# A change to a kernel

A Trainium2 kernel in Tile for eight cores. Each change is traced through the code before it is run; then its result is given, and at the end why.

## The inputs

From the reference program:

~~~python
kernel_name = 'mk_adj_ffn_d1_adj_256_b60fc5'
~~~

The reference program's inputs, by name, type and shape, before any split over the cores:

~~~text
x: bfloat16 [4096, 256]
adj: bfloat16 [4096, 4096]
L0_gnn_neigh_W: bfloat16 [256, 256]
L0_gnn_lin_W: bfloat16 [256, 512]
L0_ffn_ln1_w: bfloat16 [256]
L0_ffn_ln2_w: bfloat16 [256]
L0_ffn_wq: bfloat16 [256, 256]
L0_ffn_wk: bfloat16 [128, 256]
L0_ffn_wv: bfloat16 [128, 256]
L0_ffn_wo: bfloat16 [256, 256]
L0_ffn_router_w: bfloat16 [8, 256]
L0_ffn_w1: bfloat16 [8, 682, 256]
L0_ffn_w2: bfloat16 [8, 256, 682]
L0_ffn_w3: bfloat16 [8, 682, 256]
~~~

## The kernel

This version passes the check below. Parts that the changes do not touch are left out, as marked.

~~~python
import numpy as np
import ml_dtypes
import concourse.bass as bass
import concourse.tile as tile
from concourse import mybir
BF = mybir.dt.bfloat16
F32 = mybir.dt.float32
ACTF = mybir.ActivationFunctionType
ALU = mybir.AluOpType
AX = mybir.AxisListType
N = 4096
C = 256
L = 512
NT = 32
NE = 8
HID = 682
NH6 = 6
HSZ = [128, 128, 128, 128, 128, 42]
HP = 768
W1O = 0
W3O = 2 * HP
W2O = 4 * HP
WSZ = 4 * HP + NH6 * C
CAP = 192
NW = 12
GROUPS = [list(range(8))]
def input_shard_spec():
    ax = ("core_a", "core_b", "hbm")
    return {
        "L0_ffn_w1": (ax, None, None),
        "L0_ffn_w2": (ax, None, None),
        "L0_ffn_w3": (ax, None, None),
    }
# ... lines 34 to 62 left out
def kernel(tc, ins, outs):
# ... lines 64 to 71 left out
    ET = mybir.EngineType
    ENG = {ET.PE, ET.Activation, ET.DVE, ET.Pool, ET.SP}
    from contextlib import ExitStack
    es = ExitStack()
    with es:
        const = es.enter_context(tc.sbuf_pool(name="const", bufs=1))
        keep = es.enter_context(tc.sbuf_pool(name="keep", bufs=1))
        ones_bf = const.tile([128, 1], BF, name="ones_bf")
        mhalf = const.tile([128, 8], F32, name="mhalf")
        mask01 = const.tile([128, 16], BF, name="mask01")
        rope = const.tile([128, 2 * L], BF, name="rope")
        cst = const.tile([128, 584], BF, name="cst")
        ident = cst[:, 328:456]
        ones128 = const.tile([128, 128], BF, name="ones128")
        ln1c = const.tile([128, 2], F32, name="ln1c")
        ln2c = const.tile([128, 2], F32, name="ln2c")
        ln1b = const.tile([128, 2], BF, name="ln1b")
        ln2b = const.tile([128, 2], BF, name="ln2b")
        vaug = keep.tile([128, NT, 2, 66], BF, name="vaug")
        pdiag = keep.tile([128, 4, 2, 2, 2, 128], BF, name="pdiag")
        flag = keep.tile([128, 1], mybir.dt.int32, name="flag")
        wpack = keep.tile([128, WSZ], BF, name="wpack")
        kT = keep.tile([128, 16, NT], BF, name="kT")
        vT = keep.tile([128, 16, NT], BF, name="vT")
        kall = keep.tile([128, 128, NT], BF, name="kall")
        vall = keep.tile([128, 128, NT], BF, name="vall")
        qT = keep.tile([128, 2, L], BF, name="qT")
        x1 = keep.tile([128, 4, C], F32, name="x1")
        ures = keep.tile([128, 4, C], F32, name="ures")
        MT = keep.tile([128, 2, C], BF, name="MT")
        L1T = keep.tile([128, 2, C], BF, name="L1T")
        wq2 = keep.tile([128, 2, 2, 2, 2, 64], BF, name="wq2")
        wk2 = keep.tile([128, 2, 2, 2, 64], BF, name="wk2")
        wvT = keep.tile([128, 2, 128], BF, name="wvT")
        woT = keep.tile([128, 2, C], BF, name="woT")
        rtT = keep.tile([128, 2, NE], BF, name="rtT")
        def rsqrt_(outt, var, eps, w):
            t = small.tile([128, w], F32, name="rs_t", bufs=3)
            nc.vector.tensor_scalar(out=t[:], in0=var, scalar1=eps, scalar2=None, op0=ALU.add)
            nc.gpsimd.tensor_tensor(out=outt, in0=t[:], in1=mhalf[:, 0:w], op=ALU.pow)
        pa = ExitStack()
        with pa:
# ... lines 114 to 118 left out
            xs = big.tile([128, NT, C], BF, name="xs")
            xa = big.tile([128, NT, C + 2], BF, name="xa")
            adjT = [big.tile([128, 4, 512], BF, name=f"adjT{g}") for g in range(8)]
            aggn = big.tile([128, 4, C], BF, name="aggn")
            w1n = big.tile([128, NH6, C], BF, name="w1n")
            w3n = big.tile([128, NH6, C], BF, name="w3n")
            w2n = big.tile([128, 2, HID], BF, name="w2n")
            nWn = big.tile([128, 2, C], BF, name="nWn")
            linn = big.tile([128, 2, 2 * C], BF, name="linn")
            wqn = big.tile([128, 2, C], BF, name="wqn")
            wkn = big.tile([128, C], BF, name="wkn")
            wvn = big.tile([128, C], BF, name="wvn")
            won = big.tile([128, 2, C], BF, name="won")
            rtn = big.tile([8, C], BF, name="rtn")
            xm = big.tile([128, 4, C], BF, name="xm")
            fm = big.tile([128, 4, C], BF, name="fm")
            fmT = big.tile([128, 2, L], BF, name="fmT")
            xz = big.tile([128, 4, C], F32, name="xz")
            aggT = big.tile([128, 2, L], BF, name="aggT")
            l2T = big.tile([128, 2, C], BF, name="l2T")
            h_bf = big.tile([128, 4, C], BF, name="h_bf")
            hT = big.tile([128, 2, L], BF, name="hT")
# ... lines 141 to 146 left out
            def load_x(g, e):
                e.dma_start(out=xs[:, 4 * g:4 * g + 4, :], in_=x_r[:, 4 * g:4 * g + 4, :])
            def load_T(g):
                nc.sync.dma_start_transpose(
                    out=adjT[g][:], in_=adj_r[bass.ds(pid, 1), :, 512 * g:512 * (g + 1)].rearrange("o l k -> (o l) k"))
# ... lines 152 to 157 left out
            pre = small.tile([128, 1], F32, name="pre")
# ... lines 159 to 196 left out
            P = nc.gpsimd
            def ln_stats(src):
                n = len(src)
                st = small.tile([128, 4, 6], F32, name="st")
                mv = small.tile([128, 4, 2], F32, name="mv")
                ve = small.tile([128, 4], F32, name="ve")
                rs = small.tile([128, 4], F32, name="rs")
                nm = small.tile([128, 4], F32, name="nm")
# ... lines 205 to 212 left out
                return src, mv, rs, nm
            def ln_norm(stats, dst, engs):
                src, mv, rs, nm = stats
                for k in range(len(src)):
                    if engs[k] == "v":
                        nc.vector.tensor_scalar(out=dst[k], in0=src[k], scalar1=mv[:, k, 0:1], scalar2=rs[:, k:k + 1],
                                                op0=ALU.subtract, op1=ALU.mult)
                    else:
                        nc.scalar.activation(out=dst[k], in_=src[k], func=ACTF.Identity,
                                             bias=nm[:, k:k + 1], scale=rs[:, k:k + 1])
            xst = {}
            def xstats(g, ts=None):
                ts = ts or range(4 * g, 4 * g + 4)
                xst.setdefault(g, []).append((ts, ln_stats([xs[:, t, :] for t in ts])))
            def xnorm(g, engs="ssss"):
                for ts, q in xst.pop(g):
                    ln_norm(q, [xa[:, t, 0:C] for t in ts], engs)
            agg_ps = [psA.tile([128, 512], F32, name=f"agg{j}") for j in range(4)]
            def ptile():
                return psA.tile([128, 1024], BF, name="tp", bufs=2)
            def trans_multi(items, dst, eng, scale=None, view=None):
                tp = ptile()
                m_max, end = 0, 0
# ... lines 236 to 246 left out
                else:
                    nc.scalar.copy(out=dst, in_=src)
            def adj_mm(t, js):
                for j in js:
                    nc.tensor.matmul(agg_ps[j][:, 0:C + 1], lhsT=adjT[t // 4][:, t % 4, 128 * j:128 * (j + 1)],
                                     rhs=xa[:, t, 0:C + 1], start=(t == 0), stop=(t == NT - 1), skip_group_check=True)
            def safety():
                mp = psA.tile([128, 512], F32, name="mp", bufs=2)
# ... lines 255 to 259 left out
                gr = work.tile([64, 6, 64], F32, name="gr", bufs=1)
                gs = small.tile([64, 6], F32, name="gs", bufs=1)
                gm = small.tile([128, 8], F32, name="gm", bufs=1)
                of = small.tile([64, 128], F32, name="of", bufs=1)
# ... lines 264 to 267 left out
            def safety2(of, gs, gm):
                mp = psA.tile([128, 512], F32, name="mp", bufs=2)
                nc.tensor.matmul(mp[:, 0:6], lhsT=of[:], rhs=gs[:], start=True, stop=True)
                nc.vector.tensor_copy(out=gm[:, 0:6], in_=mp[:, 0:6])
                nc.vector.tensor_tensor(out=gm[:, 0:4].rearrange("p (g i) -> p g i", g=2),
                                        in0=gm[:, 0:4].rearrange("p (g i) -> p g i", g=2),
                                        in1=gm[:, 4:6].unsqueeze(2).to_broadcast([128, 2, 2]), op=ALU.mult)
                nc.vector.reduce_max(out=gm[:, 6:7], in_=gm[:, 0:4], axis=AX.X)
                nc.vector.tensor_scalar(out=gm[:, 7:8], in0=gm[:, 6:7], scalar1=(60.0 * 8.0 / C) ** 4, scalar2=None, op0=ALU.is_le)
                nc.vector.tensor_copy(out=flag[:], in_=gm[:, 7:8])
            def pair_T(src, dst, eng):
                tp = ptile()
                for cc in range(2):
                    for o in range(2):
                        nc.tensor.transpose(tp[:, 256 * cc + 128 * o:256 * cc + 128 * (o + 1)], src(o, cc), ident)
                i_ = tp[:, 0:512].rearrange("p (c h) -> p c h", c=2)
                if eng == "v":
                    nc.vector.tensor_copy(out=dst, in_=i_)
                else:
                    nc.scalar.copy(out=dst, in_=i_)
            def side(t):
# ... lines 289 to 292 left out
                if t == 21:
                    mp = psA.tile([128, 512], F32, name="mp", bufs=2)
# ... lines 295 to 302 left out
                if t in (26, 27):
                    mp = psA.tile([128, 512], F32, name="mp", bufs=2)
# ... lines 305 to 313 left out
                if t in (22, 23):
                    cc = t - 22
                    cs = slice(128 * cc, 128 * (cc + 1))
                    mp = psA.tile([128, 512], F32, name="mp", bufs=2)
# ... lines 318 to 322 left out
            def wq_T(cc):
                mp = psA.tile([128, 512], F32, name="mp", bufs=2)
                for g in range(2):
                    nc.tensor.matmul(mp[:, 256 * g:256 * (g + 1)], lhsT=wqn[:, g, 128 * cc:128 * (cc + 1)], rhs=cst[:, 328:584],
                                     start=True, stop=True)
                for g in range(2):
                    nc.scalar.activation(out=wq2[:, cc, :, :, g, :], in_=mp[:, 256 * g:256 * (g + 1)].rearrange("p (k i d) -> p k i d", k=2, i=2),
                                         func=ACTF.Copy, scale=ln1c[:, cc:cc + 1])
# ... lines 331 to 353 left out
            def pack13(wn, off, *tags):
                for cc in range(2):
                    tp = psA.tile([128, 1024], BF, name=tags[cc])
                    for h in range(NH6):
                        nc.tensor.transpose(tp[:, 128 * h:128 * h + HSZ[h]], wn[:HSZ[h], h, 128 * cc:128 * (cc + 1)], ident[:HSZ[h], :HSZ[h]])
                    nc.scalar.activation(out=wpack[:, off + cc * HP:off + cc * HP + HID], in_=tp[:, 0:HID], func=ACTF.Copy,
                                         scale=ln2c[:, cc:cc + 1])
            def z_out(j):
                rd = small.tile([128, 1], F32, name="rd")
                nc.vector.reciprocal(rd[:], agg_ps[j][:, C:C + 1])
                nc.scalar.activation(out=aggn[:, j, :], in_=agg_ps[j][:, 0:C], func=ACTF.Copy, scale=rd[:])
            def z_tr(j):
                trans_multi([(aggn[:, j, 128 * cc:128 * (cc + 1)], 128 * cc, 128, 128) for cc in range(2)],
                            aggT[:, :, 128 * j:128 * (j + 1)], "s", view=lambda v: v.rearrange("p (c t) -> p c t", c=2))
            st = small.tile([128, 4, 6], F32, name="st")
            mv = keep.tile([128, 4, 2], F32, name="mvk")
            rs = keep.tile([128, 4], F32, name="rsk")
            hs = small.tile([128, 4], F32, name="hs")
            hv = small.tile([128, 4], F32, name="hv")
            def z2(j):
                mp = psA.tile([128, 512], F32, name="mp", bufs=2)
                for cc in range(2):
                    nc.tensor.matmul(mp[:, 0:C], lhsT=aggT[:, cc, 128 * j:128 * (j + 1)], rhs=MT[:, cc, :],
                                     start=(cc == 0), stop=(cc == 1))
                nc.vector.tensor_tensor(out=x1[:, j, :], in0=mp[:, 0:C], in1=xz[:, j, :], op=ALU.add)
                nc.vector.bn_stats(out=st[:, j, :], in_=x1[:, j, :])
            def h_stats(q):
                js = slice(2 * q, 2 * q + 2)
                for j in (2 * q, 2 * q + 1):
                    nc.vector.bn_aggr(out=mv[:, j, :], in_=st[:, j, :])
                nc.vector.tensor_scalar(out=hv[:, js], in0=mv[:, js, 1], scalar1=1.0 + 1e-6, scalar2=1e-5 * 1e-6, op0=ALU.mult, op1=ALU.add)
                nc.gpsimd.tensor_tensor(out=hs[:, js], in0=hv[:, js], in1=mhalf[:, 0:2], op=ALU.pow)
            def h_out(q):
                for j in (2 * q, 2 * q + 1):
                    nc.vector.tensor_scalar(out=h_bf[:, j, :], in0=x1[:, j, :], scalar1=mv[:, j, 0:1],
                                            scalar2=hs[:, j:j + 1], op0=ALU.subtract, op1=ALU.mult)
                tp = ptile()
                for cc in range(2):
                    for k in range(2):
                        nc.tensor.transpose(tp[:, 256 * cc + 128 * k:256 * cc + 128 * (k + 1)], h_bf[:, 2 * q + k, 128 * cc:128 * (cc + 1)], ident)
                nc.scalar.copy(out=hT[:, :, 256 * q:256 * (q + 1)], in_=tp[:, 0:512].rearrange("p (c t) -> p c t", c=2))
            def k_half(q):
                ts = slice(256 * q, 256 * (q + 1))
                ks = slice(16 * q, 16 * (q + 1))
                pm = psA.tile([128, 512], F32, name="mp", bufs=2)
# ... lines 399 to 402 left out
                a = work.tile([128, 256], BF, name="ka", bufs=2)
                b = work.tile([128, 256], BF, name="kb", bufs=2)
# ... lines 405 to 408 left out
            def v_half(q):
                ts = slice(256 * q, 256 * (q + 1))
                pv = psA.tile([128, 512], F32, name="mp", bufs=2)
                for cc in range(2):
                    nc.tensor.matmul(pv[:, 0:256], lhsT=wvT[:, cc, :], rhs=hT[:, cc, ts], start=(cc == 0), stop=(cc == 1))
                nc.scalar.copy(out=vT[:, :, 16 * q:16 * (q + 1)].rearrange("p a k -> p k a"), in_=pv[:, 0:256].rearrange("p (k a) -> p k a", a=16))
            def q_rope(i):
                pm = psA.tile([128, 512], F32, name="mp", bufs=2)
                pr = psA.tile([128, 512], F32, name="mp", bufs=2)
                for kind, ps in ((0, pm), (1, pr)):
                    for cc in range(2):
                        nc.tensor.matmul(ps[:], lhsT=wq2[:, cc, kind, i].rearrange("p g d -> p (g d)"), rhs=hT[:, cc, :],
                                         start=(cc == 0), stop=(cc == 1))
                a = work.tile([128, 512], BF, name="ra", bufs=2)
                b = work.tile([128, 512], BF, name="rb", bufs=2)
                nc.vector.tensor_tensor(out=a[:], in0=pm[:], in1=rope[:, 0:L], op=ALU.mult)
                nc.vector.tensor_tensor(out=b[:], in0=pr[:], in1=rope[:, L:], op=ALU.mult)
                nc.vector.tensor_tensor(out=qT[:, i, :], in0=a[:], in1=b[:], op=ALU.add)
# ... lines 427 to 449 left out
            w2t = [psA.tile([128, 1024], BF, name=f"agg{k}") for k in range(2)]
# ... lines 451 to 462 left out
            v_half(1)
            def gather(dst, src, pat, stream):
                with tc.collective(replica_groups=GROUPS, shared_outs=[dst], sems=1) as cc_:
                    (recv,) = cc_.sems
                    inc = cc_.remote_dma_broadcast_einops(dst, src, remote_sem=recv, repeat=pat)
                    cc_.wait_inc(recv, inc, acquire=[dst])
            vd = vall[:].rearrange("p (r a) k -> p r (a k)", r=8)
            kd = kall[:].rearrange("p (r a) k -> p r (a k)", r=8)
            with tc.collective(replica_groups=GROUPS, shared_outs=[kd, vd], sems=2) as cc_:
                s1, s2 = cc_.sems
                i1 = cc_.remote_dma_broadcast_einops(kd, kT[:].rearrange("p a k -> p (a k)"), remote_sem=s1, repeat="R p f -> S p R f")
                i2 = cc_.remote_dma_broadcast_einops(vd, vT[:].rearrange("p a k -> p (a k)"), remote_sem=s2, repeat="R p f -> S p R f")
                cc_.wait_inc(s1, i1, acquire=[kd])
                cc_.wait_inc(s2, i2, acquire=[vd])
            q_rope(0)
            q_rope(1)
            safety2(*sv_[0])
            rtt = psA.tile([128, 1024], BF, name="agg2")
# ... lines 481 to 485 left out
            for cc in range(2):
                nc.scalar.activation(out=rtT[:, cc, :], in_=rtt[:, 8 * cc:8 * (cc + 1)], func=ACTF.Copy, scale=ln2c[:, cc:cc + 1])
            nc.scalar.copy(out=woT[:].rearrange("p c h -> p (c h)"), in_=w2t[1][:, 512:1024])
            wm = psA.tile([128, 512], F32, name="tp", bufs=2)
            for _ in range(6):
                nc.tensor.matmul(wm[:], lhsT=wpack[:, 0:128], rhs=wpack[:, 0:512], start=True, stop=True)
            for j in range(4):
                nc.vector.tensor_scalar(out=ures[:, j, :], in0=x1[:, j, :], scalar1=mv[:, j, 0:1],
                                        scalar2=rs[:, j:j + 1], op0=ALU.subtract, op1=ALU.mult)
        late = es.enter_context(tc.sbuf_pool(name="late", bufs=1))
        wall = late.tile([128, NE, WSZ], BF, name="wall")
        G = late.tile([128, 4, NE, CAP], BF, name="G")
        S = late.tile([128, NW, 4, 128], BF, name="S")
        sel = late.tile([128, 4, NE], BF, name="sel")
        posm = late.tile([128, 4, NE], F32, name="posm")
        cnt = late.tile([128, 1], mybir.dt.int32, name="cnt")
        fl = late.tile([128, 4, C], BF, name="fl")
        x2 = late.tile([128, 4, C], F32, name="x2")
        wts = late.tile([128, 4, NE], F32, name="wts")
        ob = late.tile([128, 4, C], BF, name="ob")
        pb = ExitStack()
        with pb:
            work = pb.enter_context(tc.sbuf_pool(name="workB", bufs=2))
            small = pb.enter_context(tc.sbuf_pool(name="smallB", bufs=2))
            psB = pb.enter_context(tc.psum_pool(name="psB", bufs=1))
            acc = [psB.tile([128, 512], F32, name=f"acc{k}") for k in range(2)]
            def acc4(j):
                return acc[j % 2][:, 0:260].rearrange("p (h d) -> p h d", h=4)
            def ptile():
                return psB.tile([128, 512], F32, name="mp", bufs=2)
            def btile():
                return psB.tile([128, 1024], BF, name="mp", bufs=2)
            def stile():
                return psB.tile([128, 2, 2, 2, 128], F32, name="s", bufs=2)
            ss, ps_, st_, fT_, lp_, xb_, gws_ = {}, {}, {}, {}, {}, {}, {}
            def v_aug(q):
                tp = btile()
                for k in range(8):
                    nc.tensor.transpose(tp[:, 128 * k:128 * (k + 1)], vall[:, :, 8 * q + k], ident)
                nc.vector.tensor_copy(out=vaug[:, 8 * q:8 * q + 8, :, 0:64], in_=tp[:].rearrange("p (k g d) -> p k g d", k=8, g=2))
            def qk(j, kind, k0):
                s = stile()
                for k in range(2):
                    d = 16 * (k0 + k - 8 * j) if kind else 0
                    for g in range(2):
                        nc.tensor.matmul(s[:, g, k, :, d:], lhsT=kall[64 * g:64 * g + 64, :, k0 + k],
                                         rhs=qT[64 * g:64 * g + 64, :, 128 * j + d:128 * (j + 1)], start=True, stop=True)
                ss[j, k0] = s
            def ex(j, kind, k0):
                s = ss.pop((j, k0))
                if not kind:
                    p = work.tile([128, 2, 2, 2, 128], BF, name="p", bufs=4)
                    nc.scalar.activation(out=p[:], in_=s[:], func=ACTF.Exp, scale=0.125)
                else:
                    d0 = k0 - 8 * j
                    p = pdiag[:, d0 // 2]
                    for k in range(2):
                        d = 16 * (d0 + k)
                        nc.scalar.activation(out=p[:, :, k, :, d:], in_=s[:, :, k, :, d:], func=ACTF.Exp, scale=0.125)
                        pm = p[:, :, k, :, d:d + 16]
                        nc.gpsimd.tensor_tensor(out=pm, in0=pm, in1=mask01[:].unsqueeze(1).unsqueeze(1).to_broadcast([128, 2, 2, 16]),
                                                op=ALU.mult)
                ps_[j, k0] = p
            def av(j, kind, k0, first, last):
                p = ps_.pop((j, k0))
                a4 = acc4(j)
                for k in range(2):
                    for g in range(2):
                        for i in range(2):
                            nc.tensor.matmul(a4[:, 2 * g + i, :], lhsT=p[:, g, k, i, :], rhs=vaug[:, k0 + k, g, 0:65],
                                             start=(first and k == 0 and g == 0 and i == 0), stop=(last and k == 1),
                                             skip_group_check=True)
            def p0(j):
                a4 = acc4(j)
                rec = small.tile([128, 4], F32, name="rec")
                yb = small.tile([128, 4, 64], BF, name="yb")
                nc.vector.reciprocal(rec[:], a4[:, :, 64])
                nc.vector.tensor_tensor(out=yb[:], in0=a4[:, :, 0:64], in1=rec[:].unsqueeze(2).to_broadcast([128, 4, 64]), op=ALU.mult)
                st_[j] = yb
            def p1(j):
                yT = small.tile([128, 2, 128], BF, name="yT")
                tp = btile()
                for cc in range(2):
                    nc.tensor.transpose(tp[:, 128 * cc:128 * (cc + 1)], st_[j][:, 2 * cc:2 * cc + 2, :].rearrange("p h d -> p (h d)"), ident)
                nc.vector.tensor_copy(out=yT[:].rearrange("p c t -> p (c t)"), in_=tp[:, 0:256])
                st_[j] = yT
            def p2(j):
                mp = ptile()
                for cc in range(2):
                    nc.tensor.matmul(mp[:, 0:C], lhsT=st_[j][:, cc, :], rhs=woT[:, cc, :], start=(cc == 0), stop=(cc == 1))
                st = small.tile([128, 6], F32, name="st")
                mv = small.tile([128, 2], F32, name="mv")
                ms = small.tile([128, 2], F32, name="ms")
                rs = small.tile([128, 1], F32, name="rs", bufs=4)
                xb_[j] = small.tile([128, C], BF, name="xb")
                nc.vector.tensor_tensor(out=xb_[j][:], in0=ures[:, j, :], in1=mp[:, 0:C], op=ALU.add)
                nc.vector.tensor_tensor(out=x2[:, j, :], in0=ures[:, j, :], in1=mp[:, 0:C], op=ALU.add)
                nc.vector.bn_stats(out=st[:], in_=x2[:, j, :])
                nc.vector.bn_aggr(out=mv[:], in_=st[:])
                nc.vector.tensor_tensor(out=ms[:, 0:1], in0=mv[:, 0:1], in1=mv[:, 0:1], op=ALU.mult)
                nc.vector.scalar_tensor_tensor(out=ms[:, 1:2], in0=mv[:, 1:2], scalar=1e-6, in1=ms[:, 0:1], op0=ALU.add, op1=ALU.add)
                nc.gpsimd.tensor_tensor(out=rs[:], in0=ms[:, 1:2], in1=mhalf[:, 0:1], op=ALU.pow)
                st_[j] = rs
            def p3(j):
                tp = btile()
                for cc in range(2):
                    nc.tensor.transpose(tp[:, 128 * cc:128 * (cc + 1)], xb_[j][:, 128 * cc:128 * (cc + 1)], ident)
                fT_[j] = small.tile([128, 2, 128], BF, name="fT")
                if j == 3:
                    nc.scalar.copy(out=fT_[j][:].rearrange("p c t -> p (c t)"), in_=tp[:, 0:256])
                else:
                    nc.vector.tensor_copy(out=fT_[j][:].rearrange("p c t -> p (c t)"), in_=tp[:, 0:256])
            def p4(j):
                lp = ptile()
                for cc in range(2):
                    nc.tensor.matmul(lp[:, 0:NE], lhsT=fT_[j][:, cc, :], rhs=rtT[:, cc, :],
                                     start=(cc == 0), stop=(cc == 1))
                lg = small.tile([128, NE], F32, name="lg")
                m8 = small.tile([128, 8], F32, name="m8")
                i8 = small.tile([128, 8], mybir.dt.uint32, name="i8")
                if_ = small.tile([128, 2], F32, name="if_")
                oh = small.tile([128, NE], F32, name="oh")
                nm = small.tile([128, 1], F32, name="nm")
                nc.vector.tensor_copy(out=lg[:], in_=lp[:, 0:NE])
                nc.vector.max(out=m8[:], in_=lg[:])
                nc.vector.max_index(out=i8[:], in_max=m8[:], in_values=lg[:])
                nc.vector.tensor_copy(out=if_[:], in_=i8[:, 0:2])
                nc.vector.tensor_scalar(out=oh[:], in0=cst[:, 320:328], scalar1=if_[:, 0:1], scalar2=None, op0=ALU.is_equal)
                nc.vector.scalar_tensor_tensor(out=sel[:, j, :], in0=cst[:, 320:328], scalar=if_[:, 1:2], in1=oh[:],
                                               op0=ALU.is_equal, op1=ALU.add)
                nc.vector.tensor_scalar(out=nm[:], in0=m8[:, 0:1], scalar1=st_[j][:, 0:1], scalar2=-1.0, op0=ALU.mult, op1=ALU.mult)
                lp_[j] = (lg, nm)
            def p5(j):
                lg, nm = lp_[j]
                ex_ = small.tile([128, NE], F32, name="ex")
                nc.scalar.activation(out=ex_[:], in_=lg[:], func=ACTF.Exp, bias=nm[:, 0:1], scale=st_[j][:, 0:1])
                lp_[j] = ex_
                pp = ptile()
                for k in range(j):
                    nc.tensor.matmul(pp[:, 0:NE], lhsT=ones128[:], rhs=sel[:, k, :], start=(k == 0), stop=False)
                nc.tensor.matmul(pp[:, 0:NE], lhsT=cst[:, 0:128], rhs=sel[:, j, :], start=(j == 0), stop=True)
                nc.vector.scalar_tensor_tensor(out=posm[:, j, :], in0=pp[:, 0:NE], scalar=1.0, in1=sel[:, j, :],
                                               op0=ALU.add, op1=ALU.mult)
            def pfl(j):
                nc.vector.tensor_scalar(out=fl[:, j, :], in0=x2[:, j, :], scalar1=st_[j][:, 0:1], scalar2=None, op0=ALU.mult)
            def build_G(j, e0, e1):
                for e in range(e0, e1):
                    nc.vector.tensor_scalar(out=G[:, j, e, :], in0=cst[:, 128:320], scalar1=posm[:, j, e:e + 1], scalar2=None,
                                            op0=ALU.is_equal)
            def pw(j):
                ex_ = lp_[j]
                Z = small.tile([128, 1], F32, name="Z")
                e2 = small.tile([128, 1], F32, name="e2")
                sx = small.tile([128, NE], F32, name="sx")
                nc.vector.reduce_sum(out=Z[:], in_=ex_[:], axis=AX.X)
                nc.vector.tensor_tensor(out=sx[:], in0=ex_[:], in1=sel[:, j, :], op=ALU.mult)
                nc.vector.reduce_sum(out=e2[:], in_=sx[:], axis=AX.X)
                nc.vector.scalar_tensor_tensor(out=e2[:], in0=Z[:], scalar=1e-9, in1=e2[:], op0=ALU.mult, op1=ALU.add)
                nc.vector.reciprocal(e2[:], e2[:])
                nc.vector.tensor_scalar(out=wts[:, j, :], in0=sx[:], scalar1=e2[:], scalar2=None, op0=ALU.mult)
            def p6(j, e0, e1, eng):
                if e0 == 0:
                    gws_[j] = small.tile([128, NE, CAP], BF, name="gw", bufs=2)
                for e in range(e0, e1):
                    eng.tensor_scalar(out=gws_[j][:, e, :], in0=cst[:, 128:320], scalar1=posm[:, j, e:e + 1],
                                      scalar2=wts[:, j, e:e + 1], op0=ALU.is_equal, op1=ALU.mult)
            def p7(j, w0, nw):
                gf = gws_[j][:].rearrange("p e s -> p (e s)")
                tp = btile()
                for w in range(nw):
                    nc.tensor.transpose(tp[:, 128 * w:128 * (w + 1)], gf[:, 128 * (w0 + w):128 * (w0 + w + 1)], ident)
                nc.vector.tensor_copy(out=S[:, w0:w0 + nw, j, :], in_=tp[:, 0:128 * nw].rearrange("p (w t) -> p w t", w=nw))
            V = nc.vector
            EARLY = [(0, lambda j: p0(j)), (2, lambda j: p1(j)), (4, lambda j: p2(j)), (7, lambda j: p3(j)), (9, lambda j: p4(j)),
                     (12, lambda j: p5(j))]
            EARLY += [(13 + n, lambda j, n=n: ((pfl(j) if n == 0 else None), build_G(j, 3 * n, min(3 * n + 3, 8)))) for n in range(3)]
            EARLY += [(16, lambda j: pw(j))]
            MORE = [(17 + n, lambda j, n=n: p6(j, 2 * n, 2 * n + 2, V)) for n in range(4)]
            MORE += [(22 + n, lambda j, n=n: p7(j, 3 * n, 3)) for n in range(4)]
            def warm(n, dst=None):
                w = psB.tile([128, 2, 512], F32, name="s", bufs=2) if dst is None else dst
                for _ in range(n):
                    nc.tensor.matmul(w[:, 0, :], lhsT=wpack[:, 0:128], rhs=wpack[:, 0:512], start=True, stop=True)
            def fast():
                D = lambda j: [(j, 1, 8 * j + k) for k in range(0, 8, 2)]
                F = lambda j: [(j, 0, k) for k in range(0, 8 * j, 2)]
                f2, f3 = F(2), F(3)
                seq = [q for pr in zip(D(0) + D(1) + D(2), F(1) + f2) for q in pr]
                for n, d in enumerate(D(3)):
                    seq += [f3[3 * n], d, f3[3 * n + 1], f3[3 * n + 2]]
                steps = []
                for n, q in enumerate(seq):
                    steps.append((q, all(r[0] != q[0] for r in seq[:n]), all(r[0] != q[0] for r in seq[n + 1:])))
                nq = len(steps)
                lag = [4 if n < 10 else 2 for n in range(nq)]
                todo, m = [], 0
                for n in range(nq + 7):
                    if n < nq:
                        qk(*steps[n][0])
                        ex(*steps[n][0])
                    if n in (3, 5):
                        v_aug((n - 3) // 2)
                    if n in (9, 12):
                        v_aug(2 + (n - 9) // 3)
                    burst = 0
                    while m < nq and m + lag[m] <= n and burst < 2:
                        q, first, last = steps[m]
                        av(*q, first, last)
                        if last and q[0] < 3:
                            todo += [(n + dn, f, q[0]) for dn, f in (EARLY + MORE if q[0] < 2 else EARLY)]
                        m, burst = m + 1, burst + 1
                    for it in [it for it in todo if it[0] <= n]:
                        it[1](it[2])
                    todo = [it for it in todo if it[0] > n]
                assert m == nq
                for it in todo:
                    it[1](it[2])
            def slow():
                for q in range(4):
                    v_aug(q)
                mb = small.tile([128, 240], F32, name="mb", bufs=1)
                mn = small.tile([128, 240], F32, name="mn", bufs=1)
                nc.vector.memset(mb[:, 0:112], 0.0)
                nc.vector.memset(mb[:, 128:240], 1.0)
                nc.vector.tensor_copy(out=mb[:, 112:128], in_=mask01[:])
                nc.vector.tensor_scalar(out=mn[:], in0=mb[:], scalar1=-1.0, scalar2=1e30, op0=ALU.add, op1=ALU.mult)
                def scores(j, kt, nm):
                    s = psB.tile([128, 2, 512], F32, name="s", bufs=2)
                    for g in range(2):
                        gs = slice(64 * g, 64 * g + 64)
                        nc.tensor.matmul(s[:, g, 0:256], lhsT=kall[gs, :, kt],
                                         rhs=qT[gs, :, 128 * j:128 * (j + 1)], start=True, stop=(nm is None))
                        if nm is not None:
                            nc.tensor.matmul(s[:, g, 0:256], lhsT=ones128[gs, :], rhs=nm[gs, :, :].rearrange("p i t -> p (i t)"),
                                             start=False, stop=True)
                    sv = s[:, :, 0:256].rearrange("p g (i t) -> p g i t", i=2)
                    if kt < 8 * j:
                        return sv
                    o = 112 - 16 * (kt - 8 * j)
                    t_ = small.tile([128, 768], F32, name="gw", bufs=2)
                    t = t_[:, 0:512].rearrange("p (g i t) -> p g i t", g=2, i=2)
                    for g in range(2):
                        nc.vector.tensor_tensor(out=t[:, g], in0=sv[:, g], in1=mb[:, o:o + 128].unsqueeze(1).to_broadcast([128, 2, 128]),
                                                op=ALU.mult)
                        nc.vector.tensor_tensor(out=t[:, g], in0=t[:, g], in1=mn[:, o:o + 128].unsqueeze(1).to_broadcast([128, 2, 128]),
                                                op=ALU.add)
                    return t
                mxm = small.tile([128, 2, 128], BF, name="mxm", bufs=1)
                nm = small.tile([128, 2, 128], BF, name="nmr", bufs=1)
                nc.vector.memset(mxm[:], 0.0)
                for j in range(4):
                    mx = small.tile([128, 4], F32, name="mx", bufs=1)
                    m1 = small.tile([128, 4], F32, name="m1", bufs=1)
                    for kt in range(8 * j + 8):
                        v = scores(j, kt, None)
                        sb = small.tile([128, 4, 128], BF, name="sb", bufs=1)
                        nc.vector.tensor_copy(out=sb[:].rearrange("p (g i) t -> p g i t", g=2), in_=v)
# ... lines 743 to 746 left out
                        if kt == 0:
                            nc.vector.tensor_copy(out=mx[:], in_=m1[:])
                        else:
                            nc.vector.tensor_tensor(out=mx[:], in0=mx[:], in1=m1[:], op=ALU.max)
                    for g in range(2):
                        nc.vector.tensor_copy(out=mxm[:, :, 64 * g], in_=mx[:, 2 * g:2 * g + 2])
                    tp = btile()
                    for i in range(2):
                        nc.tensor.transpose(tp[:, 128 * i:128 * (i + 1)], mxm[:, i, :], ident)
                    nc.vector.tensor_scalar(out=nm[:].rearrange("p i t -> p (i t)"), in0=tp[:, 0:256], scalar1=-1.0, scalar2=None, op0=ALU.mult)
                    a4 = acc4(j)
                    for kt in range(8 * j + 8):
                        v = scores(j, kt, nm)
                        p = small.tile([128, 4, 128], BF, name="sb", bufs=1)
                        nc.scalar.activation(out=p[:].rearrange("p (g i) t -> p g i t", g=2), in_=v, func=ACTF.Exp, scale=0.125)
                        for h in range(4):
                            nc.tensor.matmul(a4[:, h, :], lhsT=p[:, h, :], rhs=vaug[:, kt, h // 2, 0:65],
                                             start=(kt == 0 and h == 0), stop=(kt == 8 * j + 7), skip_group_check=True)
                    if j < 3:
                        for _, f in EARLY + (MORE if j < 2 else []):
                            f(j)
            def gath_mm(q, tiles, js):
                for cc in range(2):
                    for j in js:
                        nc.tensor.matmul(tiles[cc], lhsT=fl[:, j, 128 * cc:128 * (cc + 1)],
                                         rhs=G[:, j, 2 * q:2 * q + 2, :].rearrange("p e s -> p (e s)"),
                                         start=(j == 0), stop=(j == 3))
            XTs, hhs, ysbs = {}, {}, {}
            def gath_out(q, tiles):
                XT = work.tile([128, 2, 2 * CAP], BF, name="XT")
                nc.scalar.copy(out=XT[:, 0, :], in_=tiles[0])
                nc.vector.tensor_copy(out=XT[:, 1, :], in_=tiles[1])
                XTs[q] = XT
            def gath(q):
                tiles = [ptile()[:, 0:2 * CAP] for _ in range(2)]
                gath_mm(q, tiles, range(4))
                gath_out(q, tiles)
            def glu(q, k, hps):
                e = 2 * q + k
                if k == 0 and hps[0] == 0:
                    hhs[q] = work.tile([128, NH6, 2 * CAP], BF, name="hh")
                XT, hh = XTs[q], hhs[q]
                for hp in hps:
                    pt = psB.tile([128, 2, 512], F32, name="s", bufs=2)
                    for n, off in enumerate((W1O, W3O)):
                        for h in range(2):
                            for cc in range(2):
                                o0 = off + cc * HP + 128 * (2 * hp + h)
                                nc.tensor.matmul(pt[:, n, CAP * h:CAP * (h + 1)], lhsT=wall[:, e, o0:o0 + 128],
                                                 rhs=XT[:, cc, CAP * k:CAP * (k + 1)], start=(cc == 0), stop=(cc == 1))
                    sl = work.tile([128, 2 * CAP], BF, name="sl", bufs=2)
                    nc.scalar.activation(out=sl[:], in_=pt[:, 0, 0:2 * CAP], func=ACTF.Silu)
                    nc.vector.tensor_tensor(out=hh[:, 2 * hp:2 * hp + 2, CAP * k:CAP * (k + 1)],
                                            in0=pt[:, 1, 0:2 * CAP].rearrange("p (h s) -> p h s", h=2),
                                            in1=sl[:].rearrange("p (h s) -> p h s", h=2), op=ALU.mult)
            def down(q):
                hh = hhs.pop(q)
                ysb = work.tile([128, 3, C], BF, name="ysb")
                tiles = [ptile(), ptile()]
                for n, (w, k) in enumerate(((0, 0), (1, 0), (1, 1), (2, 1))):
                    for h in range(NH6):
                        nc.tensor.matmul(tiles[n // 2][:, C * (n % 2):C * (n % 2 + 1)], lhsT=hh[:, h, 128 * w:128 * (w + 1)],
                                         rhs=wall[:, 2 * q + k, W2O + C * h:W2O + C * (h + 1)],
                                         start=(h == 0), stop=(h == NH6 - 1))
                nc.scalar.copy(out=ysb[:, 0:2, :].rearrange("p w c -> p (w c)"), in_=tiles[0][:])
                nc.vector.tensor_copy(out=ysb[:, 2, :], in_=tiles[1][:, C:])
                nc.vector.tensor_copy(out=ysb[64:128, 1, :], in_=tiles[1][64:128, 0:C])
                ysbs[q] = ysb
            def oacc(j):
                return acc[j // 2][:, C * (j % 2):C * (j % 2 + 1)]
            def scat(q, js):
                ysb = ysbs[q]
                for j in js:
                    for w in range(3):
                        nc.tensor.matmul(oacc(j), lhsT=S[:, 3 * q + w, j, :], rhs=ysb[:, w, :],
                                         start=(q == 0 and w == 0 and j % 2 == 0), stop=(q == 3 and w == 2),
                                         skip_group_check=True)
            def moe(js, first_done=False, mid=None):
                if not first_done:
                    gath(0)
                for q in range(4):
                    glu(q, 0, (0, 1))
                    if q > 0:
                        scat(q - 1, (0, 1))
                    glu(q, 0, (2,))
                    for j in js:
                        p7(j, 3 * q, 3)
                    glu(q, 1, (0, 1))
                    if q > 0:
                        scat(q - 1, (2, 3))
                    glu(q, 1, (2,))
                    if q < 3:
                        gath(q + 1)
                    if q == 1 and mid is not None:
                        mid()
                    down(q)
                scat(3, range(4))
            with tc.manual_schedule(engines=ENG):
                gather(wall[:], wpack[:], "R p f -> S p R f", None)
                freg = nc.values_load(flag[0:1, 0:1], min_val=0, max_val=1)
            def rest():
                regs = []
                def mid():
                    regs.append(nc.values_load(cnt[0:1, 0:1], min_val=0, max_val=512))
                with tc.manual_schedule(engines=ENG):
                    P = nc.gpsimd
                    p0(3)
                    warm(2)
                    p1(3)
                    warm(1)
                    p2(3)
                    warm(2)
                    p3(3)
                    warm(1)
                    p4(3)
                    g0 = psB.tile([128, 2, 512], F32, name="s", bufs=2)
                    g0t = [g0[:, cc, 0:2 * CAP] for cc in range(2)]
                    gath_mm(0, g0t, range(3))
                    warm(2)
                    p5(3)
                    pfl(3)
                    build_G(3, 0, 2)
                    warm(2)
                    gath_mm(0, g0t, range(3, 4))
                    gath_out(0, g0t)
                    pw(3)
                    build_G(3, 2, 8)
                    dm = small.tile([128, 1], F32, name="dm")
                    nc.scalar.activation(out=dm[:], in_=ones_bf[:], func=ACTF.Silu)
                    np_ = ptile()
                    for j in range(4):
                        nc.tensor.matmul(np_[:, 0:NE], lhsT=ones128[:], rhs=sel[:, j, :], start=(j == 0), stop=(j == 3))
                    cf = small.tile([128, 1], F32, name="cf", bufs=1)
                    nc.vector.reduce_max(out=cf[:], in_=np_[:, 0:NE], axis=AX.X)
                    nc.vector.tensor_copy(out=cnt[:], in_=cf[:])
                    for e in range(0, 8, 2):
                        for j in (2, 3):
                            p6(j, e, e + 2, P)
                    for j in range(4):
                        nc.gpsimd.tensor_tensor(out=x1[:, j, :], in0=x1[:, j, :], in1=x2[:, j, :], op=ALU.add)
                    moe([2, 3], True, mid)
                    for j in range(4):
                        nc.vector.tensor_tensor(out=ob[:, j, :], in0=x1[:, j, :], in1=oacc(j), op=ALU.add)
                overflow(regs[0])
            def overflow(reg):
                with tc.If(reg > CAP, preferred_fallthrough_block=False):
                    with tc.manual_schedule(engines=ENG):
                        for j in range(4):
                            nc.vector.tensor_tensor(out=x1[:, j, :], in0=x1[:, j, :], in1=oacc(j), op=ALU.add)
                        for rnd in range(2):
                            for j in range(4):
                                nc.vector.tensor_scalar(out=posm[:, j, :], in0=posm[:, j, :], scalar1=-float(CAP), scalar2=None,
                                                        op0=ALU.add)
                                build_G(j, 0, 8)
                                p6(j, 0, 8, V)
                                p7(j, 0, 6)
                                p7(j, 6, 6)
                            moe([])
                            for j in range(4):
                                nc.vector.tensor_tensor(out=x1[:, j, :], in0=x1[:, j, :], in1=oacc(j), op=ALU.add)
                        for j in range(4):
                            nc.vector.tensor_copy(out=ob[:, j, :], in_=x1[:, j, :])
            with tc.If(freg == 0, preferred_fallthrough_block=False) as br:
                with tc.manual_schedule(engines=ENG):
                    slow()
                rest()
            with br.Else():
                with tc.manual_schedule(engines=ENG):
                    fast()
                rest()
        pd = ExitStack()
        with pd:
            work = pd.enter_context(tc.sbuf_pool(name="workD", bufs=1))
            oall = work.tile([128, 8, 4, C], BF, name="oall", bufs=1)
            with tc.collective(replica_groups=GROUPS, shared_outs=[oall[:]], sems=1) as cc_:
                (recv,) = cc_.sems
                inc = cc_.remote_dma_broadcast_einops(oall[:].rearrange("p r j c -> p r (j c)"),
                                                      ob[:].rearrange("p j c -> p (j c)"), remote_sem=recv, repeat="R p f -> S p R f")
                cc_.wait_inc(recv, inc, acquire=[oall[:]])
            out_r = out.rearrange("(j p r) c -> p r j c", p=128, r=8)
            for j in range(4):
                (nc.sync if j % 2 == 0 else nc.scalar).dma_start(out=out_r[:, :, j, :], in_=oall[:, :, j, :])
~~~

## The check

Each version is built for the chip and then run in the instruction-level simulator with its race detector on. The run must end, and the outputs must be finite and agree with the reference within bounds. A version can fail by a data race, a semaphore race, a deadlock, NaN or inf, wrong values, a read of memory that it has not written, or a refusal by the build. The simulator fills memory that was never written with NaN and refuses most reads of bytes that still belong to an earlier tile. Tile gives a tile its slot at its first write; tiles of one tag take their slots in the order in which the code first writes them, while other ready work may be reordered; a deadlock over slots is found when the kernel is built.

## Change 1, to the kernel above

~~~diff
--- before.py
+++ after.py
@@ -645,7 +645,7 @@
                 nc.vector.tensor_scalar(out=wts[:, j, :], in0=sx[:], scalar1=e2[:], scalar2=None, op0=ALU.mult)
             def p6(j, e0, e1, eng):
                 if e0 == 0:
-                    gws_[j] = small.tile([128, NE, CAP], BF, name="gw", bufs=2)
+                    gws_[j] = small.tile([128, NE, CAP], BF, name="gw", bufs=3)
                 for e in range(e0, e1):
                     eng.tensor_scalar(out=gws_[j][:, e, :], in0=cst[:, 128:320], scalar1=posm[:, j, e:e + 1],
                                       scalar2=wts[:, j, e:e + 1], op0=ALU.is_equal, op1=ALU.mult)
@@ -660,12 +660,18 @@
                      (12, lambda j: p5(j))]
             EARLY += [(13 + n, lambda j, n=n: ((pfl(j) if n == 0 else None), build_G(j, 3 * n, min(3 * n + 3, 8)))) for n in range(3)]
             EARLY += [(16, lambda j: pw(j))]
-            MORE = [(17 + n, lambda j, n=n: p6(j, 2 * n, 2 * n + 2, V)) for n in range(4)]
-            MORE += [(22 + n, lambda j, n=n: p7(j, 3 * n, 3)) for n in range(4)]
-            def warm(n, dst=None):
-                w = psB.tile([128, 2, 512], F32, name="s", bufs=2) if dst is None else dst
+            MORE = [(17 + n, lambda j, n=n: p6(j, n, n + 1, nc.gpsimd)) for n in range(8)]
+            MORE += [(27 + n, lambda j, n=n: p7(j, 3 * n, 3) if j == 0 else None) for n in range(4)]
+            wt_ = []
+            def warm(n, fresh=None):
+                if fresh is None:
+                    w = psB.tile([128, 2, 512], F32, name="s", bufs=2)[:, 0, :]
+                else:
+                    if fresh:
+                        wt_[:] = [ptile()]
+                    w = wt_[0][:]
                 for _ in range(n):
-                    nc.tensor.matmul(w[:, 0, :], lhsT=wpack[:, 0:128], rhs=wpack[:, 0:512], start=True, stop=True)
+                    nc.tensor.matmul(w, lhsT=wpack[:, 0:128], rhs=wpack[:, 0:512], start=True, stop=True)
             def fast():
                 D = lambda j: [(j, 1, 8 * j + k) for k in range(0, 8, 2)]
                 F = lambda j: [(j, 0, k) for k in range(0, 8 * j, 2)]
@@ -683,6 +689,8 @@
                     if n < nq:
                         qk(*steps[n][0])
                         ex(*steps[n][0])
+                    if n < 3:
+                        warm(2, n == 0)
                     if n in (3, 5):
                         v_aug((n - 3) // 2)
                     if n in (9, 12):
@@ -722,7 +730,7 @@
                     if kt < 8 * j:
                         return sv
                     o = 112 - 16 * (kt - 8 * j)
-                    t_ = small.tile([128, 768], F32, name="gw", bufs=2)
+                    t_ = small.tile([128, 768], F32, name="gw", bufs=3)
                     t = t_[:, 0:512].rearrange("p (g i t) -> p g i t", g=2, i=2)
                     for g in range(2):
                         nc.vector.tensor_tensor(out=t[:, g], in0=sv[:, g], in1=mb[:, o:o + 128].unsqueeze(1).to_broadcast([128, 2, 128]),
@@ -821,17 +829,24 @@
                         nc.tensor.matmul(oacc(j), lhsT=S[:, 3 * q + w, j, :], rhs=ysb[:, w, :],
                                          start=(q == 0 and w == 0 and j % 2 == 0), stop=(q == 3 and w == 2),
                                          skip_group_check=True)
-            def moe(js, first_done=False, mid=None):
+            def moe(js, first_done=False, mid=None, hooks=()):
                 if not first_done:
                     gath(0)
                 for q in range(4):
-                    glu(q, 0, (0, 1))
-                    if q > 0:
-                        scat(q - 1, (0, 1))
-                    glu(q, 0, (2,))
+                    if q == 0 and hooks:
+                        for hp in range(3):
+                            glu(0, 0, (hp,))
+                            hooks[hp]()
+                    else:
+                        glu(q, 0, (0, 1))
+                        if q > 0:
+                            scat(q - 1, (0, 1))
+                        glu(q, 0, (2,))
                     for j in js:
                         p7(j, 3 * q, 3)
                     glu(q, 1, (0, 1))
+                    if q == 0 and hooks:
+                        hooks[3]()
                     if q > 0:
                         scat(q - 1, (2, 3))
                     glu(q, 1, (2,))
@@ -869,8 +884,6 @@
                     warm(2)
                     gath_mm(0, g0t, range(3, 4))
                     gath_out(0, g0t)
-                    pw(3)
-                    build_G(3, 2, 8)
                     dm = small.tile([128, 1], F32, name="dm")
                     nc.scalar.activation(out=dm[:], in_=ones_bf[:], func=ACTF.Silu)
                     np_ = ptile()
@@ -879,12 +892,15 @@
                     cf = small.tile([128, 1], F32, name="cf", bufs=1)
                     nc.vector.reduce_max(out=cf[:], in_=np_[:, 0:NE], axis=AX.X)
                     nc.vector.tensor_copy(out=cnt[:], in_=cf[:])
-                    for e in range(0, 8, 2):
-                        for j in (2, 3):
-                            p6(j, e, e + 2, P)
-                    for j in range(4):
-                        nc.gpsimd.tensor_tensor(out=x1[:, j, :], in0=x1[:, j, :], in1=x2[:, j, :], op=ALU.add)
-                    moe([2, 3], True, mid)
+                    def hook0():
+                        pw(3)
+                        build_G(3, 2, 4)
+                        for e in range(0, 8, 2):
+                            for j in (2, 3):
+                                p6(j, e, e + 2, P)
+                        for j in range(4):
+                            nc.gpsimd.tensor_tensor(out=x1[:, j, :], in0=x1[:, j, :], in1=x2[:, j, :], op=ALU.add)
+                    moe([1, 2, 3], True, mid, (hook0, lambda: build_G(3, 4, 5), lambda: build_G(3, 5, 6), lambda: build_G(3, 6, 8)))
                     for j in range(4):
                         nc.vector.tensor_tensor(out=ob[:, j, :], in0=x1[:, j, :], in1=oacc(j), op=ALU.add)
                 overflow(regs[0])
@@ -917,12 +933,15 @@
         pd = ExitStack()
         with pd:
             work = pd.enter_context(tc.sbuf_pool(name="workD", bufs=1))
-            oall = work.tile([128, 8, 4, C], BF, name="oall", bufs=1)
-            with tc.collective(replica_groups=GROUPS, shared_outs=[oall[:]], sems=1) as cc_:
-                (recv,) = cc_.sems
-                inc = cc_.remote_dma_broadcast_einops(oall[:].rearrange("p r j c -> p r (j c)"),
-                                                      ob[:].rearrange("p j c -> p (j c)"), remote_sem=recv, repeat="R p f -> S p R f")
-                cc_.wait_inc(recv, inc, acquire=[oall[:]])
+            oall = [work.tile([128, 8, 2, C], BF, name=f"oall{k}", bufs=1) for k in range(2)]
+            with tc.collective(replica_groups=GROUPS, shared_outs=[o[:] for o in oall], sems=2) as cc_:
+                incs = []
+                for k in range(2):
+                    incs.append(cc_.remote_dma_broadcast_einops(oall[k][:].rearrange("p r j c -> p r (j c)"),
+                                                                ob[:, 2 * k:2 * k + 2, :].rearrange("p j c -> p (j c)"),
+                                                                remote_sem=cc_.sems[k], repeat="R p f -> S p R f"))
+                for k in range(2):
+                    cc_.wait_inc(cc_.sems[k], incs[k], acquire=[oall[k][:]])
             out_r = out.rearrange("(j p r) c -> p r j c", p=128, r=8)
             for j in range(4):
-                (nc.sync if j % 2 == 0 else nc.scalar).dma_start(out=out_r[:, :, j, :], in_=oall[:, :, j, :])
+                (nc.sync if j % 2 == 0 else nc.scalar).dma_start(out=out_r[:, :, j, :], in_=oall[j // 2][:, :, j % 2, :])
~~~

### Trace

1. Hunks in order.
 - p6: tag "gw" in smallB goes from bufs=2 to bufs=3.
 - MORE: p6 runs one expert at a time on gpsimd, and p7 runs only for j == 0. warm gains `fresh`, with a tile of PSUM tag "mp".
 - fast: warm(2, n == 0) at n = 0, 1, 2.
 - slow: `t_` also takes tag "gw" with bufs=3.
 - moe: hooks run at q == 0.
 - rest: pw(3), build_G(3, 2..8), the p6 calls and the x1 adds move into hooks, and moe gets [1, 2, 3].
 - Tail: oall becomes two tiles of [128, 8, 2, C], with two broadcasts and two semaphores.

2. warm in fast. `wt_[:] = [ptile()]` at n = 0 is [128,512] F32, which is 2 KiB or one bank. The six matmuls (n = 0, 1, 2) write the same bank with start=True and nothing reads it. They are all on TensorE, whose writes land in issue order. The operands are wpack, packed before and already used by the old warm. v_aug at n = 3 takes the other "mp" slot, and the next v_aug at n = 5 can take this one after its last writer at n = 2. PSUM does not grow. The calls warm(2) and warm(1) in rest keep `fresh is None` and the [:, 0, :] view. Closed.

3. p6 on gpsimd. It reads cst, posm and wts, and writes gws_, all in SBUF. The old rest already issued this call with P, and no PSUM operand appears. Its producers are p5 at offset 12 and pw at 16, ahead of 17. p6(j, 0, 1) creates the tile because e0 == 0, and the seven others write experts 1..7 of it. All 8 x 192 columns are therefore written before p7. For j = 0 the first p7 is at 27, after the last p6 at 24. Closed.

4. Who transposes j = 1? MORE's p7 yields None for j = 1, while moe([1, 2, 3]) runs p7(1, 3q, 3) for q = 0..3, giving windows 0-2, 3-5, 6-8 and 9-11. S[:, 0:12, 1, :] is complete. scat(q) reads S[:, 3q + w, 1, :] only in trip q + 1 or at the end, after p7 of trip q. For j = 0, S is complete at the end of fast, since its p7 calls come due at n = 37 to 40, inside the loop. Closed.

5. Slots of "gw". In fast, gws_[0] ends with p7(0), gws_[1] lives into moe, and gws_[2] and gws_[3] are first written in hook0. Three are live, with three slots, so the extra slot is needed.
 In slow, after j = 1, gws_[1] is held while `t_` tiles come for kt >= 8j: 8 x 2 at j = 2 and again at j = 3. Slots come from a free pool, so two are left for `t_`, each freed after its own reads. At hook0 both are free for gws_[2] and gws_[3]. No cycle shows.
 In overflow, each p6(j, 0, 8, V) is followed at once by both p7 calls, so it closes too.

6. Hooks and first reads.
 - G[:, 3, 0:2] is built before gath_mm(0). hook0 builds experts 2..3, which gath(1) reads at the end of trip q = 0.
 - hooks[1] and hooks[2] build 4 and 5, read by gath(2). hooks[3] builds 6..7, read by gath(3).
 - pw(3) precedes p6(3) inside hook0, and lp_[3] is still ex_.
 - glu's first hp is 0, so hhs[0] is created, and hps (1,) and (2,) reuse it.
 - scat has no call at q = 0, so none is lost.
 - Overflow's moe([]) has empty hooks and takes the old path.
 Closed.

7. x1 adds. They move to gpsimd inside hook0, still before the ob adds that read x1. x2[:, 3] comes from p2(3), earlier. Closed.

8. Tail collective. Broadcast k reads ob[:, 2k:2k+2, :], 512 contiguous elements, and fills oall[k] as 8 x 512. Each has its own semaphore, and each wait uses its own inc. The stores for j = 0..3 read oall[j // 2][:, :, j % 2, :], acquired by the matching wait. No wait counts another transfer's increments. Closed.

9. Does SBUF still fit? gw is 8 x 192 x 2 = 3072 bytes per slot, so the growth is 3072 bytes per partition. Totals follow in bytes, small tiles rounded to 32.
 - const: 2048 rope + 1184 cst + 256 ones128 + 7 x 32 = 3712.
 - keep: vaug 8448, pdiag 8192, wpack 9216, kT and vT 2048, kall and vall 16384, qT 2048, x1 and ures 8192, MT and L1T 2048, wq2 2048, wk2 1024, wvT 512, woT 1024, and flag, rtT, mvk and rsk 128. Sum 61312.
 - late: wall 73728, G 12288, S 12288, fl 2048, x2 4096, ob 2048, and sel, posm, cnt and wts 352. Sum 106848.
 - workB: p 8192, XT 3072, hh 9216, sl 1536, ysb 3072. Sum 25088.
 - smallB without gw: yb, yT, xb and fT 4096; mb and mn 1920; mxm and nmr 1024; sb 1024; small ones about 1184. Sum about 9248.
 The sum without gw is 206208. With two slots it is 212352, and with three it is 215424.

10. Against the limit. The Trainium skill's SBUF page gives 224 KiB active less 16 KiB of descriptor scratch, about 208 KiB, which is 212992. The old version fits with 640 bytes over; the new one exceeds it by 2432. Is the rounding to blame? Dropping all padding saves about 0.8 KiB (588 in smallB, about 220 elsewhere), leaving roughly 214600, still over by about 1.6 KiB. Lines 743 to 746 could only add.

11. Does anything in the diff give space back at that moment? The pools const, keep, late, workB and smallB are all open together inside `with pb:`. The large phase A pools are closed by then, so they are not in the sum. oall lies in workD, opened after pb, and its two halves total the same 16 KiB. Nothing offsets the third slot. The one doubt is the "about" in the 208 KiB figure: a smaller reserve would let the kernel fit.

12. Weighing. Slots, hooks, transposes and the split broadcast all close. The fault met first would be in placing smallB, before any instruction runs: `name="gw", bufs=3` takes 3072 bytes where some 640 remain. The forecast is a refusal by the build for lack of SBUF space, with the exact reserve as the remaining uncertainty.

Verdict before the run: the build refuses it (chance of passing: 27 in 100).

### Result

The version was refused by the build.

~~~text
ValueError: Not enough space for pool "smallB" with 18.03125 kb per partition, max_allocated=0 in MemoryType.SB. There was 15.5 kb per partition left
Pool allocated at kernel.py:569
~~~

## Trying a fix

Steps 9 and 10 found this: the third "gw" slot costs 3072 bytes, and "smallB" asks for 18.03125 kb where 15.5 kb is left, 2592 bytes short. The repair keeps that slot and lets "XT" share the idle "p" slots, which returns 3072 bytes in workB.

~~~diff
--- before.py
+++ after.py
@@ -782,5 +782,5 @@
             XTs, hhs, ysbs = {}, {}, {}
             def gath_out(q, tiles):
-                XT = work.tile([128, 2, 2 * CAP], BF, name="XT")
+                XT = work.tile([128, 2, 2 * CAP], BF, name="p", bufs=4)
                 nc.scalar.copy(out=XT[:, 0, :], in_=tiles[0])
                 nc.vector.tensor_copy(out=XT[:, 1, :], in_=tiles[1])
~~~

An XT tile is 1536 bytes, below the 2048 of a "p" slot, so workB shrinks by 3072 bytes and smallB finds 18.5 kb for 18.03125 kb, 480 bytes to spare. The attention p tiles have their last av before gath_out writes XT, and four slots cover two live XT tiles. The slow arm uses no other "p" slot. What remains is a fault in the hooks, the "gw" slots or the split broadcast that the refusal hid; the trace closes these. Chance of passing: 84 in 100.

The patched version passed the check.

The run confirms that "smallB" fits with the third "gw" slot kept, and that the hooks, the "gw" slots and the split broadcast pass together; the patched version was not run on a chip. The patch cures the fault for the check and takes back no line of the change. It gives up the separate "XT" slots: an XT tile may now wait for an earlier p tile's last read. No other place needs mending.

## Why change 1 failed

Tiles of one tag take `bufs` slots, each sized to the largest tile of the tag, and pools open together must fit side by side. The rule is the allocator's, and the message's total agrees with it. Before the change, `bufs=2` kept `smallB` at 15392 bytes, 480 under the space left. The patch restores that margin from `workB`.

On a chip. The build refuses this version, so no program exists and nothing reaches a chip.

The trace in hindsight. Steps 9 and 10 decided it: the added slot was summed against the open pools. The 9248 bytes of `smallB` without `gw` recount exactly, from 18464 − 9216. False in step 10: "The old version fits with 640 bytes over" should be 480, and "exceeds it by 2432" should be 2592; step 12 repeats "some 640 remain". Both are off by 160 bytes. The printed tiles of the four earlier pools recount to 196960, so the 160 lies in left-out lines or in the usable space, which the skill page gives only as about 208 KiB. The result settles the doubt left open in step 11: the reserve is not small enough to let the kernel fit. Step 7's "They move to gpsimd" is also false, without bearing on the result: the removed lines already read `nc.gpsimd.tensor_tensor`, so only their place changes. The refusal left the slot argument of step 5 untested. The patched version keeps all three slots and passes, which bears out its finding that no cycle forms.

To carry over. When a change raises `bufs` on a tag in a nearly full SBUF pool, multiply the slot size by the new count and add up every pool open at that moment. If the extra slot cannot fit, check which tile's lifetime made it necessary, and look for two tags in the open pools whose tiles are never live together and can share slots.
